# Whole fused kernel: pre-norm pooled-attention layer followed by a shared-plus-top-2 expert feed-forward, hand-scheduled over five engines with explicit semaphores

A Trainium2 kernel in raw Bass, reviewed for correctness before it was run.

## The reference

~~~python
import numpy as np
import jax
import jax.numpy as jnp
def _softmax(x, axis=-1):
    return jax.nn.softmax(x, axis=axis)
def _gelu(x):
    return jax.nn.gelu(x, approximate=True)
def _silu(x):
    return jax.nn.silu(x)
def _sigmoid(x):
    return jax.nn.sigmoid(x)
def _layernorm(x, axis=-1, eps=1e-05):
    m = jnp.mean(x, axis=axis, keepdims=True)
    v = jnp.var(x, axis=axis, keepdims=True)
    return (x - m) / jnp.sqrt(v + eps)
def _scatter_add(tgt, idx, src, axis=0):
    return tgt.at[idx].add(src)
def _segment_sum(src, seg, n):
    return jax.ops.segment_sum(src, seg, n)
kernel_name = 'mk_seq_preln_d1_jaxref_r4_123956'
def setup_inputs(seed: int=0):
    np.random.seed(seed)
    _w = jnp.asarray
    def _L0_attn_setup():
        import jax, jax.numpy as jnp
        import numpy as np
        B, S, D, H = (4, 1024, 256, 16)
        DH = D // H
        key = jax.random.key(seed)
        ks = jax.random.split(key, 6)
        std = 0.02
        return {'hidden_states': jax.random.normal(ks[0], (B, S, D), jnp.float32), 'Wq': jax.random.normal(ks[1], (D, D), jnp.float32) * std, 'bq': jnp.zeros((D,), jnp.float32), 'Wqa': jax.random.normal(ks[2], (D, H), jnp.float32) * std, 'bqa': jnp.zeros((H,), jnp.float32), 'Wk': jax.random.normal(ks[3], (D, D), jnp.float32) * std, 'bk': jnp.zeros((D,), jnp.float32), 'Wka': jax.random.normal(ks[4], (D, H), jnp.float32) * std, 'bka': jnp.zeros((H,), jnp.float32), 'Wt': jax.random.normal(ks[5], (D, D), jnp.float32) * std, 'bt': jnp.zeros((D,), jnp.float32)}
    _L0_attn_in = _L0_attn_setup()
    def _L0_ffn_setup():
        import jax, jax.numpy as jnp
        import numpy as np
        D, H, O, E, TOPK = (256, 1024, 256, 8, 2)
        B, S = (4, 256)
        key = jax.random.key(seed)
        ks = jax.random.split(key, 12)
        std = 0.02
        return {'hidden_states': jax.random.normal(ks[0], (B, S, D), dtype=jnp.float32), 'norm_weight': jnp.ones((D,), dtype=jnp.float32), 'router_w': jax.random.normal(ks[1], (E, D), dtype=jnp.float32) * std, 'sw1': jax.random.normal(ks[2], (D, H), dtype=jnp.float32) * (1.0 / np.sqrt(D)), 'sb1': jnp.zeros((H,), dtype=jnp.float32), 'sw2': jax.random.normal(ks[3], (H, O), dtype=jnp.float32) * (1.0 / np.sqrt(H)), 'sb2': jnp.zeros((O,), dtype=jnp.float32), 'ew1': jax.random.normal(ks[4], (E, D, H), dtype=jnp.float32) * (1.0 / np.sqrt(D)), 'eb1': jnp.zeros((E, H), dtype=jnp.float32), 'ew2': jax.random.normal(ks[5], (E, H, O), dtype=jnp.float32) * (1.0 / np.sqrt(H)), 'eb2': jnp.zeros((E, O), dtype=jnp.float32)}
    _L0_ffn_in = _L0_ffn_setup()
    _d = {'L0_attn_hidden_states': _L0_attn_in['hidden_states'], 'L0_attn_Wq': _L0_attn_in['Wq'], 'L0_attn_bq': _L0_attn_in['bq'], 'L0_attn_Wqa': _L0_attn_in['Wqa'], 'L0_attn_bqa': _L0_attn_in['bqa'], 'L0_attn_Wk': _L0_attn_in['Wk'], 'L0_attn_bk': _L0_attn_in['bk'], 'L0_attn_Wka': _L0_attn_in['Wka'], 'L0_attn_bka': _L0_attn_in['bka'], 'L0_attn_Wt': _L0_attn_in['Wt'], 'L0_attn_bt': _L0_attn_in['bt'], 'L0_ffn_norm_weight': _L0_ffn_in['norm_weight'], 'L0_ffn_router_w': _L0_ffn_in['router_w'], 'L0_ffn_sw1': _L0_ffn_in['sw1'], 'L0_ffn_sb1': _L0_ffn_in['sb1'], 'L0_ffn_sw2': _L0_ffn_in['sw2'], 'L0_ffn_sb2': _L0_ffn_in['sb2'], 'L0_ffn_ew1': _L0_ffn_in['ew1'], 'L0_ffn_eb1': _L0_ffn_in['eb1'], 'L0_ffn_ew2': _L0_ffn_in['ew2'], 'L0_ffn_eb2': _L0_ffn_in['eb2']}
    _x0 = _d['L0_attn_hidden_states']
    _d['L0_attn_hidden_states'] = jax.random.normal(jax.random.fold_in(jax.random.key(seed), 1), (2, 2048, 256), dtype=_x0.dtype)
    del _x0
    return _d
def reference(L0_attn_hidden_states, L0_attn_Wq, L0_attn_bq, L0_attn_Wqa, L0_attn_bqa, L0_attn_Wk, L0_attn_bk, L0_attn_Wka, L0_attn_bka, L0_attn_Wt, L0_attn_bt, L0_ffn_norm_weight, L0_ffn_router_w, L0_ffn_sw1, L0_ffn_sb1, L0_ffn_sw2, L0_ffn_sb2, L0_ffn_ew1, L0_ffn_eb1, L0_ffn_ew2, L0_ffn_eb2):
    def _L0_attn_ref(hidden_states, Wq, bq, Wqa, bqa, Wk, bk, Wka, bka, Wt, bt):
        import jax, jax.numpy as jnp
        import numpy as np
        B, S, D, H = (4, 1024, 256, 16)
        DH = D // H
        b, s, dm = hidden_states.shape
        h = bqa.shape[0]
        dh = dm // h
        scale = 1.0 / np.sqrt(dh)
        mixed_q = hidden_states @ Wq + bq
        mixed_k = hidden_states @ Wk + bk
        q_score = (mixed_q @ Wqa + bqa) * scale
        q_w = jax.nn.softmax(q_score, axis=1)
        pooled_q = jnp.einsum('bsh,bshd->bhd', q_w, mixed_q.reshape(b, s, h, dh))
        pooled_q = pooled_q.reshape(b, 1, dm)
        mixed_qk = mixed_k * pooled_q
        k_score = (mixed_qk @ Wka + bka) * scale
        k_w = jax.nn.softmax(k_score, axis=1)
        pooled_k = jnp.einsum('bsh,bshd->bhd', k_w, mixed_qk.reshape(b, s, h, dh))
        wv = pooled_k[:, None, :, :] * mixed_q.reshape(b, s, h, dh)
        wv = wv.reshape(b, s, dm)
        return wv @ Wt + bt + mixed_q
    def _L0_ffn_ref(hidden_states, norm_weight, router_w, sw1, sb1, sw2, sb2, ew1, eb1, ew2, eb2):
        import jax, jax.numpy as jnp
        import numpy as np
        D, H, O, E, TOPK = (256, 1024, 256, 8, 2)
        B, S = (4, 256)
        b, s, d = hidden_states.shape
        var = jnp.mean(jnp.square(hidden_states), axis=-1, keepdims=True)
        normed = hidden_states * jax.lax.rsqrt(var + 1e-08) * norm_weight
        shared = jnp.maximum(normed @ sw1 + sb1, 0.0) @ sw2 + sb2
        flat = normed.reshape(-1, d)
        T = flat.shape[0]
        probs = jax.nn.sigmoid(flat @ router_w.T)
        scores, idx = jax.lax.top_k(probs, TOPK)
        w = scores / (jnp.sum(scores, axis=-1, keepdims=True) + 1e-06)
        comb = jnp.zeros((T, E), dtype=flat.dtype)
        comb = comb.at[jnp.arange(T)[:, None], idx].add(w)
        h = jnp.maximum(jnp.einsum('td,edh->teh', flat, ew1) + eb1[None, :, :], 0.0)
        eo = jnp.einsum('teh,eho->teo', h, ew2) + eb2[None, :, :]
        routed = jnp.einsum('teo,te->to', eo, comb)
        return shared + routed.reshape(b, s, -1)
    x = L0_attn_hidden_states
    x = x + _L0_attn_ref(_layernorm(x, axis=-1), L0_attn_Wq, L0_attn_bq, L0_attn_Wqa, L0_attn_bqa, L0_attn_Wk, L0_attn_bk, L0_attn_Wka, L0_attn_bka, L0_attn_Wt, L0_attn_bt)
    x = x + _L0_ffn_ref(_layernorm(x, axis=-1), L0_ffn_norm_weight, L0_ffn_router_w, L0_ffn_sw1, L0_ffn_sb1, L0_ffn_sw2, L0_ffn_sb2, L0_ffn_ew1, L0_ffn_eb1, L0_ffn_ew2, L0_ffn_eb2)
    return x
_drawn_inputs = setup_inputs
def setup_inputs(seed=0):
    import zlib
    import numpy as np
    out = dict(_drawn_inputs(seed))
    spreads = {'L0_attn_bq': (0.0, 0.1),
     'L0_attn_bqa': (0.0, 2.0),
     'L0_attn_bk': (0.0, 0.624),
     'L0_attn_bka': (0.0, 2.0),
     'L0_attn_bt': (0.0, 0.1),
     'L0_ffn_norm_weight': (1.0, 0.2),
     'L0_ffn_sb1': (0.0, 0.1),
     'L0_ffn_sb2': (0.0, 0.1),
     'L0_ffn_eb1': (0.0, 0.1),
     'L0_ffn_eb2': (0.0, 0.1)}
    factors = {'L0_attn_Wqa': 47.661, 'L0_attn_Wk': 25.165, 'L0_attn_Wka': 33.281, 'L0_attn_Wt': 5.296}
    for name, (base, spread) in spreads.items():
        noise = np.random.default_rng([zlib.crc32(name.encode()), seed]).standard_normal(out[name].shape)
        drawn = base * np.exp(spread * noise) if base else spread * noise
        out[name] = jnp.asarray(drawn.astype(out[name].dtype))
    for name, factor in factors.items():
        out[name] = (out[name] * factor).astype(out[name].dtype)
    return out
~~~

## The kernel

A first version; none has passed the check yet.

The kernel keeps all 4096 tokens resident in SBUF and folds the attention weights, so that scores, pooling and output projection become a few small matmuls per batch plus one 256x256 matrix applied to the normalised tokens. LayerNorm and RMS norm are merged into one per-token scale. Tokens are then routed on chip to their top two experts, scattered into 39 blocks of 256 rows in DRAM, run through double-buffered expert weights and gathered back with their routing weights. The shared expert is computed half before and half after the routed blocks, to cover the scatter and gather traffic.

~~~python
from contextlib import ExitStack
import numpy as np
import concourse.bass as bass
from concourse import mybir
ALU = mybir.AluOpType
ACT = mybir.ActivationFunctionType
F32 = mybir.dt.float32
I32 = mybir.dt.int32
U32 = mybir.dt.uint32
X = mybir.AxisListType.X
P = 128
D, KD = 256, 2
H, MH = 1024, 8
E = 8
NH = 16
B, S = 2, 2048
T = B * S
NT = T // P
CH = 8
NC = NT // CH
BLK = 256
NB = (2 * T - E) // BLK + E
NBP = NB + 1
SH = S // BLK
W2 = KD * H
WROW = 2 * W2
EPS_LN, EPS_RMS, EPS_W = 1e-5, 1e-8, 1e-6
SCALE = float(D // NH) ** -0.5
MAXT = S * B // BLK
C_ID, C_TRI, C_ONE = 0, P, 2 * P
C_EYE = 3 * P
C_HM = C_EYE + KD * D
C_SEL = C_HM + KD * NH
C_IOTA = C_SEL + 2 * NH
C_SCAN = C_IOTA + NT * E
C_THR = C_SCAN + E * NT
C_BLK = C_THR + E * MAXT
C_HALF = C_BLK + NBP * E
C_ALL = C_HALF + NT
A_WQ, A_WK, A_WT = 0, KD * D, 2 * KD * D
A_WQT, A_WKT = 3 * KD * D, 4 * KD * D
A_WQA = 5 * KD * D
A_WKA = A_WQA + KD * 32
A_BQ = A_WKA + KD * 32
A_BK = A_BQ + KD
A_NW = A_BK + KD
A_RW = A_NW + KD
A_BQA = A_RW + KD * E
A_BKA = A_BQA + 1
A_ALL = A_BKA + 1
def build(nc, x, consts, attn, bt, wpack, b1pack, b2pack, out):
    with ExitStack() as ctx:
        def sb(name, shape, dt=F32):
            return ctx.enter_context(nc.sbuf_tensor(name, shape, dt))
        def ps(name, shape):
            return ctx.enter_context(nc.psum_tensor(name, shape, F32))
        def sem(name):
            return ctx.enter_context(nc.semaphore(name))
        xs = nc.dram_tensor("expert_in", [NB * BLK, D], F32).ap()
        ys = nc.dram_tensor("expert_out", [NB * BLK, D], F32).ap()
        x_sb = sb("x_sb", [P, NT, D])
        z_sb = sb("z_sb", [P, NT, D])
        xT = sb("xT", [P, KD, T])
        cst = sb("cst", [P, C_ALL])
        att = sb("att", [P, A_ALL])
        bt_bc = sb("bt_bc", [P, D])
        cbc = sb("cbc", [P, B, D])
        bqrep = sb("bqrep", [P, KD, P])
        stats = sb("stats", [P, NT, 6])
        ssum = sb("ssum", [P, NT])
        sdif = sb("sdif", [P, NT])
        sm2 = sb("sm2", [P, NT])
        mean = sb("mean", [P, NT])
        var = sb("var", [P, NT])
        vare = sb("vare", [P, NT])
        rstd = sb("rstd", [P, NT])
        rr = sb("rr", [P, NT])
        rr2 = sb("rr2", [P, NT])
        rr3 = sb("rr3", [P, NT])
        zscale = sb("zscale", [P, NT])
        aq = sb("aq", [P, KD, 32])
        bk_ = sb("bk_", [P, KD, B * 32])
        gk = sb("gk", [P, KD, B, 32])
        prob = sb("prob", [64, S])
        eT = sb("eT", [P, S // P, B * NH])
        pool_sb = sb("pool_sb", [P, KD, B * NH])
        dtmp = sb("dtmp", [P, KD, B, NH])
        dred = sb("dred", [P, KD, B])
        pq = sb("pq", [P, KD, B])
        pk = sb("pk", [P, KD, B])
        small = sb("small", [64, 8])
        sel = sb("sel", [64, 2 * NH])
        fold = sb("fold", [P, 2, KD, B, D])
        gt, mt = fold[:, 0], fold[:, 1]
        pr = sb("pr", [P, NT, E])
        pr2 = sb("pr2", [P, NT, E])
        ra = sb("ra", [P, NT, E])
        oh1 = sb("oh1", [P, NT, E])
        oh2 = sb("oh2", [P, NT, E])
        oh = sb("oh", [P, NT, E])
        top = sb("top", [P, 8, NT])
        tot = sb("tot", [P, E, NT])
        inc = sb("inc", [P, E, NT])
        posm = sb("posm", [P, E, NT])
        blk = sb("blk", [P, 4, E])
        thr = sb("thr", [P, E, MAXT])
        bcmp = sb("bcmp", [P, NBP, E])
        eidf = sb("eidf", [P, NBP])
        eid = sb("eid", [P, NBP], I32)
        pos = sb("pos", [P, 2, NT], U32)
        w = sb("w", [P, 2, WROW])
        b1 = sb("b1", [P, 2, MH])
        b2 = sb("b2", [P, 2, D])
        xin = sb("xin", [P, 2, 2, D])
        xt = sb("xt", [P, 2, KD, BLK])
        hid = sb("hid", [P, MH, BLK])
        yo = sb("yo", [P, 2, 2, D])
        ring = fold[:].rearrange("p a k b d -> p (a k) b d")
        psT = ps("psT", [P, 2, 512])
        psU = ps("psU", [P, 4, 512])
        psD = ps("psD", [P, 2, 512])
        ident = cst[:, C_ID:C_ID + P]
        tri = cst[:, C_TRI:C_TRI + P]
        ones = cst[:, C_ONE:C_ONE + P]
        iota = cst[:, C_IOTA:C_IOTA + NT * E].rearrange("p (t e) -> p t e", e=E)
        wq = att[:, A_WQ:A_WQ + KD * D].rearrange("p (k n) -> p k n", k=KD)
        wk = att[:, A_WK:A_WK + KD * D].rearrange("p (k n) -> p k n", k=KD)
        wt = att[:, A_WT:A_WT + KD * D].rearrange("p (k n) -> p k n", k=KD)
        wqT = att[:, A_WQT:A_WQT + KD * D].rearrange("p (k n) -> p k n", k=KD)
        wkT = att[:, A_WKT:A_WKT + KD * D].rearrange("p (k n) -> p k n", k=KD)
        wqa = att[:, A_WQA:A_WQA + KD * 32].rearrange("p (k n) -> p k n", k=KD)
        wka = att[:, A_WKA:A_WKA + KD * 32].rearrange("p (k n) -> p k n", k=KD)
        rwT = att[:, A_RW:A_RW + KD * E].rearrange("p (k n) -> p k n", k=KD)
        hm = cst[:, C_HM:C_HM + KD * NH].rearrange("p (k h) -> p k h", k=KD)
        eye = cst[:, C_EYE:C_EYE + KD * D].rearrange("p (k n) -> p k n", k=KD)
        logits = psD[:, 0, 0:NT * E]
        x_rows = x.rearrange("b (t p) d -> p (b t) d", p=P)
        out_rows = out.rearrange("b (t p) d -> p (b t) d", p=P)
        xs_rows = xs.rearrange("(n p) d -> p n d", p=P)
        ys_rows = ys.rearrange("(n p) d -> p n d", p=P)
        xs_zero = xs.rearrange("(p n) d -> p (n d)", p=P)
        ZW = NB * BLK * D // P
        x_loaded = [sem(f"x_loaded{c}") for c in range(NC)]
        cst_loaded, att_loaded, bt_loaded = sem("cst_loaded"), sem("att_loaded"), sem("bt_loaded")
        w_loaded = [sem("w_loaded0"), sem("w_loaded1")]
        b2_loaded = [sem("b2_loaded0"), sem("b2_loaded1")]
        xin_loaded = [sem("xin_loaded0"), sem("xin_loaded1")]
        y_stored = [sem("y_stored0"), sem("y_stored1")]
        zero_made, zero_filled = sem("zero_made"), sem("zero_filled")
        dve_step, pool_step = sem("dve_step"), sem("pool_step")
        var_ready, rstd_ready = sem("var_ready"), sem("rstd_ready")
        xn_ready, xnT_ps, xnT_ready = sem("xn_ready"), sem("xnT_ps"), sem("xnT_ready")
        fold_ps, fold_sb = sem("fold_ps"), sem("fold_sb")
        score_ps, bias_ready, prob_ready = sem("score_ps"), sem("bias_ready"), sem("prob_ready")
        sel_ready, probT_ps, probT_ready = sem("sel_ready"), sem("probT_ps"), sem("probT_ready")
        pooled_ps, pooled_sb = sem("pooled_ps"), sem("pooled_sb")
        headed_ps, headed_sb = sem("headed_ps"), sem("headed_sb")
        mix_ready, m_ps, m_ready = sem("mix_ready"), sem("m_ps"), sem("m_ready")
        xc_ready, proj_ps, x1_ready = sem("xc_ready"), sem("proj_ps"), sem("x1_ready")
        var2_ready, zscale_ready = sem("var2_ready"), sem("zscale_ready")
        z_ready, zT_ps, zT_ready = sem("z_ready"), sem("zT_ps"), sem("zT_ready")
        logits_ps, el_ready, onehot_ready = sem("logits_ps"), sem("el_ready"), sem("onehot_ready")
        rank_ps, routed = sem("rank_ps"), sem("routed")
        scattered = sem("scattered")
        up_ps, hid_ready, down_done, out_done = sem("up_ps"), sem("hid_ready"), sem("down_done"), sem("out_done")
        blkT_ps, blkT_ready = sem("blkT_ps"), sem("blkT_ready")
        gathered = [sem(f"gathered{r}") for r in range(4)]
        combined, out_stored = sem("combined"), sem("out_stored")
        block = ctx.enter_context(nc.Block())
        @block.sync
        def _(sp):
            for c in range(NC):
                sp.dma_start(x_sb[:, c * CH:(c + 1) * CH, :],
                             x_rows[:, c * CH:(c + 1) * CH, :]).then_inc(x_loaded[c], 16)
            sp.dma_start(w[:, 1, :], wpack[E]).then_inc(w_loaded[1], 16)
            sp.dma_start(b1[:, 1, :], b1pack[E]).then_inc(w_loaded[1], 16)
            sp.dma_start(b2[:, 1, :], b2pack[E:E + 1, :].to_broadcast([P, D])).then_inc(b2_loaded[1], 16)
            sp.wait_ge(zero_made, 1)
            flat = hid[:].rearrange("p m n -> p (m n)")
            done = 0
            while done < ZW:
                n = min(MH * BLK, ZW - done)
                sp.dma_start(xs_zero[:, done:done + n], flat[:, 0:n]).then_inc(zero_filled, 16)
                done += n
            def weights(j, s):
                e = sp.value_load(eid[0:1, bass.ds(j, 1)], min_val=0, max_val=E - 1)
                sp.dma_start(w[:, s, :], wpack[bass.ds(e, 1)].rearrange("a p n -> (a p) n")).then_inc(w_loaded[s], 16)
                sp.dma_start(b1[:, s, :], b1pack[bass.ds(e, 1)].rearrange("a p n -> (a p) n")).then_inc(w_loaded[s], 16)
                return e
            def rows(j, s):
                sp.dma_start(xin[:, s, :, :], xs_rows[:, bass.ds(2 * j, 2), :]).then_inc(xin_loaded[s], 16)
            def second_bias(e, s):
                sp.dma_start(b2[:, s, :], b2pack[bass.ds(e, 1), :].to_broadcast([P, D])).then_inc(b2_loaded[s], 16)
            def store(j, s):
                sp.dma_start(ys_rows[:, bass.ds(2 * j, 2), :], yo[:, s, :, :]).then_inc(y_stored[s], 16)
            sp.wait_ge(routed, 1)
            e0 = weights(0, 0)
            second_bias(e0, 0)
            sp.wait_ge(scattered, 16 * 2 * NT)
            rows(0, 0)
            rows(1, 1)
            sp.wait_ge(down_done, SH)
            e1 = weights(1, 1)
            sp.wait_ge(out_done, SH)
            second_bias(e1, 1)
            def step(j, s):
                sp.wait_ge(down_done, SH - 1 + j)
                e = weights(j, s)
                rows(j, s)
                sp.wait_ge(out_done, SH - 1 + j)
                second_bias(e, s)
                store(j - 2, s)
            with sp.Fori(0, (NB - 3) // 2) as i:
                step(2 * i + 2, 0)
                step(2 * i + 3, 1)
            step(NB - 1, 0)
            sp.wait_ge(down_done, SH + NB - 1)
            sp.dma_start(w[:, 1, :], wpack[E]).then_inc(w_loaded[1], 16)
            sp.dma_start(b1[:, 1, :], b1pack[E]).then_inc(w_loaded[1], 16)
            sp.wait_ge(out_done, SH + NB - 1)
            sp.dma_start(b2[:, 1, :], b2pack[E:E + 1, :].to_broadcast([P, D])).then_inc(b2_loaded[1], 16)
            store(NB - 2, 1)
            sp.wait_ge(out_done, SH + NB)
            store(NB - 1, 0)
            with sp.Fori(0, SH) as i:
                for b in range(B):
                    sp.wait_ge(combined, 4 * i + 2 * b + 2)
                    sp.dma_start(out_rows[:, bass.ds(2 * i + b * (NT // B), 2), :],
                                 x_sb[:, bass.ds(2 * i + b * (NT // B), 2), :]).then_inc(out_stored, 16)
            sp.wait_ge(out_stored, 16 * 2 * SH)
        @block.gpsimd
        def _(pool):
            nc.gpsimd.memset(hid[:], 0.0).then_inc(zero_made, 1)
            count = [0]
            def link(ins):
                count[0] += 1
                ins.then_inc(pool_step, 1)
                pool.wait_ge(pool_step, count[0])
            half = cst[:, C_HALF:C_HALF + CH]
            pool.wait_ge(cst_loaded, 16)
            for c in range(NC):
                a, z = c * CH, (c + 1) * CH
                pool.wait_ge(var_ready, c + 1)
                nc.gpsimd.tensor_tensor(rstd[:, a:z], vare[:, a:z], half, ALU.pow).then_inc(rstd_ready, 1)
            pool.wait_ge(m_ready, 2)
            pool.wait_ge(xn_ready, NT)
            for t in range(NT):
                nc.gpsimd.tensor_tensor(x_sb[:, t, :], x_sb[:, t, :], cbc[:, t // (NT // B), :],
                                        ALU.add).then_inc(xc_ready, 1)
            for c in range(NC):
                a, z = c * CH, (c + 1) * CH
                pool.wait_ge(var2_ready, c + 1)
                link(nc.gpsimd.tensor_tensor(rr[:, a:z], vare[:, a:z], half, ALU.pow))
                link(nc.gpsimd.tensor_tensor(rr2[:, a:z], rr[:, a:z], rr[:, a:z], ALU.mult))
                link(nc.gpsimd.tensor_tensor(rr2[:, a:z], rr2[:, a:z], var[:, a:z], ALU.mult))
                link(nc.gpsimd.tensor_scalar(rr2[:, a:z], rr2[:, a:z], EPS_RMS, None, ALU.add))
                link(nc.gpsimd.tensor_tensor(rr3[:, a:z], rr2[:, a:z], half, ALU.pow))
                nc.gpsimd.tensor_tensor(zscale[:, a:z], rr3[:, a:z], rr[:, a:z], ALU.mult).then_inc(zscale_ready, 1)
            pool.wait_ge(zero_filled, 16 * (-(-ZW // (MH * BLK))))
            pool.wait_ge(routed, 1)
            for t in range(NT):
                for k in range(2):
                    nc.gpsimd.indirect_dma_start(
                        xs, bass.IndirectOffsetOnAxis(pos[:, k, t:t + 1], 0), z_sb[:, t, :], None
                    ).then_inc(scattered, 16)
            pool.wait_ge(y_stored[0], 16 * ((NB + 1) // 2))
            pool.wait_ge(y_stored[1], 16 * (NB // 2))
            for n in range(NT):
                i, q = divmod(n, 4)
                t = 2 * i + q % 2 + (q // 2) * (NT // B)
                if n >= 4:
                    pool.wait_ge(combined, n - 3)
                for k in range(2):
                    nc.gpsimd.indirect_dma_start(
                        ring[:, q, k, :], None, ys, bass.IndirectOffsetOnAxis(pos[:, k, t:t + 1], 0)
                    ).then_inc(gathered[q], 16)
        @block.tensor
        def _(pe):
            mm = nc.tensor.matmul
            pe.wait_ge(att_loaded, 16)
            pe.wait_ge(cst_loaded, 16)
            for k in range(KD):
                for n in range(KD):
                    mm(psD[:, 1, 32 * k:32 * k + 32], wqT[:, n, k * P:(k + 1) * P], wqa[:, n, :],
                       start=(n == 0), stop=(n == KD - 1))
            for b in range(B):
                for n in range(KD):
                    last = mm(psD[32 * b:32 * b + 32, 1, 64:65], wqa[:, n, :], att[:, A_BQ + n:A_BQ + n + 1],
                              start=(n == 0), stop=(n == KD - 1))
            last.then_inc(fold_ps, 1)
            for q in range(NT // 2):
                pe.wait_ge(xn_ready, 2 * q + 2)
                if q >= 2:
                    pe.wait_ge(xnT_ready, q - 1)
                for tt in range(2):
                    for k in range(KD):
                        last = nc.tensor.transpose(psT[:, q % 2, k * 256 + tt * P:k * 256 + (tt + 1) * P],
                                                   z_sb[:, 2 * q + tt, k * P:(k + 1) * P], ident)
                last.then_inc(xnT_ps, 1)
            def scores(lhs):
                for g in range(4):
                    for b in range(B):
                        for k in range(KD):
                            last = mm(psU[32 * b:32 * b + 32, g, :], lhs(k, b),
                                      xT[:, k, b * S + g * 512:b * S + (g + 1) * 512],
                                      start=(k == 0), stop=(k == KD - 1))
                last.then_inc(score_ps, 1)
            def pool_tokens(r):
                pe.wait_ge(prob_ready, r + 1)
                pe.wait_ge(sel_ready, r + 1)
                for i in range(S // P):
                    last = mm(psD[:, 0, 32 * i:32 * i + 32], prob[:, i * P:(i + 1) * P], sel[:, :],
                              start=True, stop=True)
                last.then_inc(probT_ps, 1)
                pe.wait_ge(probT_ready, r + 1)
                for k in range(KD):
                    for b in range(B):
                        o = 128 + k * B * NH + b * NH
                        for i in range(S // P):
                            last = mm(psD[:, 1, o:o + NH], z_sb[:, b * (S // P) + i, k * P:(k + 1) * P],
                                      eT[:, i, b * NH:(b + 1) * NH], start=(i == 0), stop=(i == S // P - 1))
                last.then_inc(pooled_ps, 1)
                pe.wait_ge(pooled_sb, r + 1)
                wmat = (wq, wk)[r]
                for n in range(KD):
                    for k in range(KD):
                        last = mm(psD[:, 1, 256 + 32 * n:288 + 32 * n], wmat[:, k, n * P:(n + 1) * P],
                                  pool_sb[:, k, :], start=(k == 0), stop=(k == KD - 1))
                last.then_inc(headed_ps, 1)
            pe.wait_ge(fold_sb, 1)
            pe.wait_ge(xnT_ready, NT // 2)
            scores(lambda k, b: aq[:, k, :])
            pool_tokens(0)
            pe.wait_ge(headed_sb, 1)
            for k in range(KD):
                for n in range(KD):
                    mm(psD[:, 1, 64 * k:64 * k + 64], wkT[:, n, k * P:(k + 1) * P],
                       gk[:, n, :, :].rearrange("p b h -> p (b h)"), start=(n == 0), stop=(n == KD - 1))
            for b in range(B):
                for n in range(KD):
                    last = mm(psD[32 * b:32 * b + 32, 1, 384:385], gk[:, n, b, :], att[:, A_BK + n:A_BK + n + 1],
                              start=(n == 0), stop=(n == KD - 1))
            last.then_inc(fold_ps, 1)
            pe.wait_ge(fold_sb, 2)
            scores(lambda k, b: bk_[:, k, 32 * b:32 * b + 32])
            pool_tokens(1)
            pe.wait_ge(mix_ready, 1)
            for b in range(B):
                for k in range(KD):
                    for n in range(KD):
                        mm(psT[:, b, k * D:(k + 1) * D], wqT[:, n, k * P:(k + 1) * P], gt[:, n, b, :],
                           start=(n == 0), stop=(n == KD - 1))
                for n in range(KD):
                    last = mm(psD[:, 1, b * D:(b + 1) * D], bqrep[:, n, :], gt[:, n, b, :],
                              start=(n == 0), stop=(n == KD - 1))
            last.then_inc(m_ps, 1)
            pe.wait_ge(m_ready, 1)
            def project(q):
                if q >= 4:
                    pe.wait_ge(x1_ready, q - 3)
                for tt in range(2):
                    t = 2 * q + tt
                    for k in range(KD):
                        last = mm(psU[:, q % 4, tt * D:(tt + 1) * D], xT[:, k, t * P:(t + 1) * P],
                                  mt[:, k, t // (NT // B), :], start=(k == 0), stop=(k == KD - 1))
                last.then_inc(proj_ps, 1)
            def turn_z(q):
                pe.wait_ge(z_ready, 2 * q + 2)
                if q >= 2:
                    pe.wait_ge(zT_ready, q - 1)
                for tt in range(2):
                    for k in range(KD):
                        last = nc.tensor.transpose(psT[:, q % 2, k * 256 + tt * P:k * 256 + (tt + 1) * P],
                                                   z_sb[:, 2 * q + tt, k * P:(k + 1) * P], ident)
                last.then_inc(zT_ps, 1)
            def router(q):
                pe.wait_ge(zT_ready, q + 1)
                for t in (2 * q, 2 * q + 1):
                    for k in range(KD):
                        last = mm(logits[:, t * E:(t + 1) * E], xT[:, k, t * P:(t + 1) * P], rwT[:, k, :],
                                  start=(k == 0), stop=(k == KD - 1))
                return last
            QC = CH // 2
            for c in range(NC + 1):
                if c < NC:
                    for q in range(c * QC, (c + 1) * QC):
                        project(q)
                if c >= 1:
                    for q in range((c - 1) * QC, c * QC):
                        turn_z(q)
                        if q >= 1:
                            router(q - 1)
            router(NT // 2 - 1).then_inc(logits_ps, 1)
            pe.wait_ge(onehot_ready, 1)
            ohf = oh[:].rearrange("p t e -> p (t e)")
            mm(psT[:, 0, 0:NT * E], tri, ohf, start=True, stop=True)
            mm(psT[:, 0, NT * E:2 * NT * E], ones, ohf, start=True, stop=True).then_inc(rank_ps, 1)
            def up(s, moving):
                for m in range(MH):
                    for k in range(KD):
                        last = mm(psU[:, m // 2, (m % 2) * BLK:(m % 2 + 1) * BLK],
                                  w[:, s, k * H + m * P:k * H + (m + 1) * P], moving(k),
                                  start=(k == 0), stop=(k == KD - 1))
                    last.then_inc(up_ps, 1)
            def down(g, s, bank, first=False):
                if not first:
                    pe.wait_ge(out_done, g - 1)
                for half in range(2):
                    for c in range(MH):
                        if half == 0:
                            pe.wait_ge(hid_ready, g * MH + c + 1)
                        last = mm(psD[:, bank, half * D:(half + 1) * D],
                                  hid[:, c, half * P:(half + 1) * P],
                                  w[:, s, W2 + c * D:W2 + (c + 1) * D], start=(c == 0), stop=(c == MH - 1))
                last.then_inc(down_done, 1)
            def shared(i, g, bank, first=False):
                up(1, lambda k: xT[:, k, bass.ds(i * BLK, BLK)])
                down(g, 1, bank, first)
            pe.wait_ge(w_loaded[1], 32)
            shared(0, 0, 0, True)
            shared(1, 1, 1, True)
            with pe.Fori(1, SH // 2) as i:
                shared(2 * i, 2 * i, 0)
                shared(2 * i + 1, 2 * i + 1, 1)
            def turn_block(j, s, uses):
                pe.wait_ge(xin_loaded[s], 16 * uses)
                for half in range(2):
                    for k in range(KD):
                        last = nc.tensor.transpose(psT[:, s, k * BLK + half * P:k * BLK + (half + 1) * P],
                                                   xin[:, s, half, k * P:(k + 1) * P], ident)
                last.then_inc(blkT_ps, 1)
            def expert(j, s, uses, next_uses):
                pe.wait_ge(blkT_ready, j + 1)
                pe.wait_ge(w_loaded[s], 32 * uses)
                up(s, lambda k: xt[:, s, k, :])
                if next_uses is not None:
                    turn_block(j + 1, 1 - s, next_uses)
                down(SH + j, s, s)
            turn_block(0, 0, 1)
            with pe.Fori(0, NB // 2) as i:
                expert(2 * i, 0, i + 1, i + 1)
                expert(2 * i + 1, 1, i + 2, i + 2)
            expert(NB - 1, 0, NB // 2 + 1, None)
            pe.wait_ge(w_loaded[1], 32 * (NB // 2 + 2))
            with pe.Fori(0, SH // 2) as i:
                shared(2 * i + SH, 2 * i + SH + NB, 1)
                shared(2 * i + SH + 1, 2 * i + SH + NB + 1, 0)
        @block.scalar
        def _(act):
            act.dma_start(att[:, :], attn).then_inc(att_loaded, 16)
            act.dma_start(cst[:, :], consts).then_inc(cst_loaded, 16)
            act.dma_start(bt_bc[:, :], bt.to_broadcast([P, D])).then_inc(bt_loaded, 16)
            copy = ACT.Copy
            for q in range(NT // 2):
                act.wait_ge(xnT_ps, q + 1)
                nc.scalar.activation(xT[:, :, q * 256:(q + 1) * 256],
                                     psT[:, q % 2, :].rearrange("p (k n) -> p k n", k=KD), copy).then_inc(xnT_ready, 1)
            for r in range(2):
                act.wait_ge(bias_ready, r + 1)
                nc.scalar.activation(prob[:, :], psU[0:64, :, :].rearrange("p g n -> p (g n)"), ACT.Exp,
                                     bias=small[:, 4:5], scale=SCALE,
                                     accum_out=small[:, 5:6]).then_inc(prob_ready, 1)
                act.wait_ge(probT_ps, r + 1)
                nc.scalar.activation(eT[:].rearrange("p i h -> p (i h)"), psD[:, 0, :], copy).then_inc(probT_ready, 1)
                act.wait_ge(pooled_ps, r + 1)
                nc.scalar.activation(pool_sb[:].rearrange("p k h -> p (k h)"), psD[:, 1, 128:192],
                                     copy).then_inc(pooled_sb, 1)
            act.wait_ge(m_ps, 1)
            for b in range(B):
                last = nc.scalar.activation(mt[:, :, b, :], psT[:, b, :].rearrange("p (k n) -> p k n", k=KD), copy)
            last.then_inc(m_ready, 1)
            for q in range(NT // 2):
                act.wait_ge(zT_ps, q + 1)
                for k in range(KD):
                    last = nc.scalar.activation(xT[:, k, q * 256:(q + 1) * 256], psT[:, q % 2, k * 256:(k + 1) * 256],
                                                copy, scale=att[:, A_NW + k:A_NW + k + 1])
                last.then_inc(zT_ready, 1)
            act.wait_ge(logits_ps, 1)
            nc.scalar.activation(pr[:].rearrange("p t e -> p (t e)"), logits, ACT.Exp, scale=-1.0).then_inc(el_ready, 1)
            def relus(g, s):
                for m in range(MH):
                    act.wait_ge(up_ps, g * MH + m + 1)
                    nc.scalar.activation(hid[:, m, :], psU[:, m // 2, (m % 2) * BLK:(m % 2 + 1) * BLK], ACT.Relu,
                                         bias=b1[:, s, m:m + 1]).then_inc(hid_ready, 1)
            def block_rows(j, s):
                act.wait_ge(blkT_ps, j + 1)
                for k in range(KD):
                    last = nc.scalar.activation(xt[:, s, k, :], psT[:, s, k * BLK:(k + 1) * BLK], copy,
                                                scale=att[:, A_NW + k:A_NW + k + 1])
                last.then_inc(blkT_ready, 1)
            act.wait_ge(zero_filled, 16 * (-(-ZW // (MH * BLK))))
            with act.Fori(0, SH) as i:
                relus(i, 1)
            block_rows(0, 0)
            with act.Fori(0, NB // 2) as i:
                relus(2 * i + SH, 0)
                block_rows(2 * i + 1, 1)
                relus(2 * i + SH + 1, 1)
                block_rows(2 * i + 2, 0)
            relus(SH + NB - 1, 0)
            with act.Fori(0, SH) as i:
                relus(i + SH + NB, 1)
        @block.vector
        def _(dve):
            count = [0]
            def link(ins):
                count[0] += 1
                ins.then_inc(dve_step, 1)
                dve.wait_ge(dve_step, count[0])
            V = nc.vector
            def moments(c, eps, ready):
                a, z = c * CH, (c + 1) * CH
                st = stats[:, a:z, :]
                V.tensor_tensor(ssum[:, a:z], st[:, :, 1], st[:, :, 4], ALU.add)
                V.tensor_tensor(sm2[:, a:z], st[:, :, 2], st[:, :, 5], ALU.add)
                link(V.tensor_tensor(sdif[:, a:z], st[:, :, 1], st[:, :, 4], ALU.subtract))
                V.tensor_scalar(mean[:, a:z], ssum[:, a:z], 0.5, None, ALU.mult)
                V.tensor_scalar(sm2[:, a:z], sm2[:, a:z], 1.0 / D, None, ALU.mult)
                link(V.scalar_tensor_tensor(sdif[:, a:z], sdif[:, a:z], 0.25, sdif[:, a:z], ALU.mult, ALU.mult))
                link(V.tensor_tensor(var[:, a:z], sdif[:, a:z], sm2[:, a:z], ALU.add))
                V.tensor_scalar(vare[:, a:z], var[:, a:z], eps, None, ALU.add).then_inc(ready, 1)
            def normalise(c):
                dve.wait_ge(rstd_ready, c + 1)
                for t in range(c * CH, (c + 1) * CH):
                    V.tensor_scalar(z_sb[:, t, :], x_sb[:, t, :], mean[:, t:t + 1], rstd[:, t:t + 1],
                                    ALU.subtract, ALU.mult).then_inc(xn_ready, 1)
            for c in range(NC):
                dve.wait_ge(x_loaded[c], 16)
                for t in range(c * CH, (c + 1) * CH):
                    last = V.bn_stats(stats[:, t, :], x_sb[:, t, :])
                link(last)
                moments(c, EPS_LN, var_ready)
                if c >= 1:
                    normalise(c - 1)
            dve.wait_ge(fold_ps, 1)
            V.tensor_copy(aq[:].rearrange("p k h -> p (k h)"), psD[:, 1, 0:64])
            V.tensor_tensor(small[:, 0:1], psD[0:64, 1, 64:65], att[0:64, A_BQA:A_BQA + 1],
                            ALU.add).then_inc(fold_sb, 1)
            normalise(NC - 1)
            dve.wait_ge(bt_loaded, 16)
            for n in range(KD):
                V.tensor_scalar(bqrep[:, n, :], ones, att[:, A_BQ + n:A_BQ + n + 1], None, ALU.mult)
            def softmax(r):
                dve.wait_ge(score_ps, r + 1)
                link(V.tensor_reduce(small[:, 1:2], psU[0:64, :, :].rearrange("p g n -> p (g n)"), X, ALU.max))
                link(V.tensor_tensor(small[:, 2:3], small[:, 1:2], small[:, 0:1], ALU.add))
                link(V.tensor_tensor(small[:, 3:4], small[:, 0:1], small[:, 2:3], ALU.subtract))
                V.tensor_scalar(small[:, 4:5], small[:, 3:4], SCALE, None, ALU.mult).then_inc(bias_ready, 1)
                dve.wait_ge(prob_ready, r + 1)
                link(V.reciprocal(small[:, 6:7], small[:, 5:6]))
                V.tensor_scalar(sel[:, :], cst[0:64, C_SEL:C_SEL + 2 * NH], small[:, 6:7], None,
                                ALU.mult).then_inc(sel_ready, 1)
            def heads(r):
                dve.wait_ge(headed_ps, r + 1)
                for n in range(KD):
                    src = psD[:, 1, 256 + 32 * n:288 + 32 * n].rearrange("p (b h) -> p b h", b=B)
                    last = V.tensor_tensor(dtmp[:, n, :, :], src, hm[:, n:n + 1, :].to_broadcast([P, B, NH]), ALU.mult)
                link(last)
                link(V.tensor_reduce(dred[:], dtmp[:], X, ALU.add))
            softmax(0)
            heads(0)
            for n in range(KD):
                last = V.tensor_scalar(pq[:, n, :], dred[:, n, :], att[:, A_BQ + n:A_BQ + n + 1], None, ALU.add)
            link(last)
            for n in range(KD):
                for b in range(B):
                    last = V.tensor_scalar(gk[:, n, b, :], wka[:, n, :], pq[:, n, b:b + 1], None, ALU.mult)
            last.then_inc(headed_sb, 1)
            dve.wait_ge(fold_ps, 2)
            V.tensor_copy(bk_[:].rearrange("p k h -> p (k h)"), psD[:, 1, 0:128])
            V.tensor_tensor(small[:, 0:1], psD[0:64, 1, 384:385], att[0:64, A_BKA:A_BKA + 1],
                            ALU.add).then_inc(fold_sb, 1)
            dve.wait_ge(fold_sb, 2)
            softmax(1)
            heads(1)
            for n in range(KD):
                last = V.tensor_scalar(dred[:, n, :], dred[:, n, :], att[:, A_BK + n:A_BK + n + 1], None, ALU.add)
            link(last)
            link(V.tensor_tensor(pk[:], dred[:], pq[:], ALU.mult))
            for n in range(KD):
                for b in range(B):
                    last = V.scalar_tensor_tensor(gt[:, n, b, :], wt[:, n, :], pk[:, n, b:b + 1], eye[:, n, :],
                                                  ALU.mult, ALU.add)
            last.then_inc(mix_ready, 1)
            dve.wait_ge(m_ps, 1)
            for b in range(B):
                last = V.tensor_tensor(cbc[:, b, :], psD[:, 1, b * D:(b + 1) * D], bt_bc[:, :], ALU.add)
            last.then_inc(m_ready, 1)
            QC = CH // 2
            for c in range(NC + 1):
                if c < NC:
                    for q in range(c * QC, (c + 1) * QC):
                        dve.wait_ge(proj_ps, q + 1)
                        dve.wait_ge(xc_ready, 2 * q + 2)
                        pair = x_sb[:, 2 * q:2 * q + 2, :]
                        V.tensor_tensor(pair, psU[:, q % 4, :].rearrange("p (t n) -> p t n", t=2), pair,
                                        ALU.add).then_inc(x1_ready, 1)
                        dve.wait_ge(x1_ready, q + 1)
                        for t in (2 * q, 2 * q + 1):
                            last = V.bn_stats(stats[:, t, :], x_sb[:, t, :])
                    link(last)
                    moments(c, EPS_LN, var2_ready)
                if c >= 1:
                    dve.wait_ge(zscale_ready, c)
                    for t in range((c - 1) * CH, c * CH):
                        V.tensor_scalar(z_sb[:, t, :], x_sb[:, t, :], mean[:, t:t + 1], zscale[:, t:t + 1],
                                        ALU.subtract, ALU.mult).then_inc(z_ready, 1)
            def over_e(ap):
                return ap.rearrange("p (t o) -> p t o", o=1).to_broadcast([P, NT, E])
            def flat(tensor):
                return tensor[:].rearrange("p t e -> p (t e)")
            dve.wait_ge(el_ready, 1)
            link(V.tensor_scalar(flat(pr), flat(pr), 1.0, None, ALU.add))
            link(V.reciprocal(flat(pr), flat(pr)))
            def best(src, row, onehot):
                link(V.tensor_reduce(top[:, row, :], src[:], X, ALU.max))
                link(V.tensor_tensor(ra[:], src[:], over_e(top[:, row, :]), ALU.is_equal))
                link(V.scalar_tensor_tensor(flat(ra), flat(ra), -float(E), iota.rearrange("p t e -> p (t e)"),
                                            ALU.mult, ALU.add))
                link(V.tensor_reduce(top[:, row + 1, :], ra[:], X, ALU.min))
                link(V.tensor_scalar(top[:, row + 1, :], top[:, row + 1, :], float(E), None, ALU.add))
                link(V.tensor_tensor(onehot[:], iota, over_e(top[:, row + 1, :]), ALU.is_equal))
            best(pr, 0, oh1)
            link(V.scalar_tensor_tensor(flat(pr2), flat(oh1), -2.0, flat(pr), ALU.mult, ALU.add))
            best(pr2, 2, oh2)
            V.tensor_tensor(flat(oh), flat(oh1), flat(oh2), ALU.add).then_inc(onehot_ready, 1)
            link(V.tensor_tensor(top[:, 4, :], top[:, 0, :], top[:, 2, :], ALU.add))
            link(V.tensor_scalar(top[:, 4, :], top[:, 4, :], EPS_W, None, ALU.add))
            link(V.reciprocal(top[:, 5, :], top[:, 4, :]))
            V.tensor_tensor(top[:, 6, :], top[:, 0, :], top[:, 5, :], ALU.mult)
            link(V.tensor_tensor(top[:, 7, :], top[:, 2, :], top[:, 5, :], ALU.mult))
            dve.wait_ge(rank_ps, 1)
            link(V.tensor_copy(tot[:], psT[:, 0, NT * E:2 * NT * E].rearrange("p (t e) -> p e t", e=E)))
            link(V.tensor_tensor_scan(inc[:].rearrange("p e t -> p (e t)"), cst[:, C_SCAN:C_SCAN + E * NT],
                                      tot[:].rearrange("p e t -> p (e t)"), 0.0, ALU.mult, ALU.add))
            link(V.tensor_tensor(thr[:], inc[:, :, NT - 1:NT].to_broadcast([P, E, MAXT]),
                                 cst[:, C_THR:C_THR + E * MAXT].rearrange("p (e m) -> p e m", e=E), ALU.is_gt))
            link(V.tensor_reduce(blk[:, 0, :], thr[:], X, ALU.add))
            link(V.tensor_tensor_scan(blk[:, 1, :], ones[:, 0:E], blk[:, 0, :], 0.0, ALU.mult, ALU.add))
            link(V.tensor_tensor(blk[:, 2, :], blk[:, 1, :], blk[:, 0, :], ALU.subtract))
            link(V.tensor_scalar(blk[:, 3, :], blk[:, 2, :], float(BLK), None, ALU.mult))
            link(V.tensor_tensor(posm[:], inc[:], tot[:], ALU.subtract))
            link(V.tensor_tensor(posm[:], posm[:], psT[:, 0, 0:NT * E].rearrange("p (t e) -> p e t", e=E), ALU.add))
            link(V.tensor_tensor(posm[:], posm[:],
                                 blk[:, 3, :].rearrange("p (e o) -> p e o", o=1).to_broadcast([P, E, NT]), ALU.add))
            for k, (onehot, prod) in enumerate(((oh1, ra), (oh2, pr2))):
                link(V.tensor_tensor(prod[:], onehot[:], posm[:].rearrange("p e t -> p t e"), ALU.mult))
                link(V.tensor_reduce(top[:, 4 + k, :], prod[:], X, ALU.add))
                V.tensor_copy(pos[:, k, :], top[:, 4 + k, :])
            link(V.tensor_tensor(bcmp[:], cst[:, C_BLK:C_BLK + NBP * E].rearrange("p (n e) -> p n e", e=E),
                                 blk[:, 1:2, :].to_broadcast([P, NBP, E]), ALU.is_ge))
            link(V.tensor_reduce(eidf[:], bcmp[:], X, ALU.add))
            link(V.tensor_scalar(eidf[:], eidf[:], float(E - 1), None, ALU.min))
            V.tensor_copy(eid[:], eidf[:]).then_inc(routed, 1)
            def shared_out(i, g, bank, base):
                dve.wait_ge(down_done, g + 1)
                pair = x_sb[:, bass.ds(2 * i + base, 2), :]
                V.tensor_tensor(pair, psD[:, bank, :].rearrange("p (t n) -> p t n", t=2), pair,
                                ALU.add).then_inc(out_done, 1)
                dve.wait_ge(out_done, g + 1)
                return V.tensor_tensor(pair, pair, b2[:, 1:2, :].to_broadcast([P, 2, D]), ALU.add)
            dve.wait_ge(b2_loaded[1], 16)
            with dve.Fori(0, SH // 2) as i:
                shared_out(2 * i, 2 * i, 0, 0)
                shared_out(2 * i + 1, 2 * i + 1, 1, 0)
            def expert_out(j, s, stored, loads):
                dve.wait_ge(down_done, SH + j + 1)
                if stored is not None:
                    dve.wait_ge(y_stored[s], 16 * stored)
                dve.wait_ge(b2_loaded[s], 16 * loads)
                V.tensor_tensor(yo[:, s, :, :], psD[:, s, :].rearrange("p (t n) -> p t n", t=2),
                                b2[:, s:s + 1, :].to_broadcast([P, 2, D]), ALU.add).then_inc(out_done, 1)
            expert_out(0, 0, None, 1)
            expert_out(1, 1, None, 2)
            with dve.Fori(1, NB // 2) as i:
                expert_out(2 * i, 0, i, i + 1)
                expert_out(2 * i + 1, 1, i, i + 2)
            expert_out(NB - 1, 0, NB // 2, NB // 2 + 1)
            def combine(t, q, i, n):
                dve.wait_ge(gathered[q], 32 * i + 32)
                row = x_sb[:, bass.ds(t, 1), :].rearrange("p a d -> p (a d)")
                link_c(V.scalar_tensor_tensor(row, ring[:, q, 0, :], top[:, 6, bass.ds(t, 1)], row,
                                              ALU.mult, ALU.add), n)
                V.scalar_tensor_tensor(row, ring[:, q, 1, :], top[:, 7, bass.ds(t, 1)], row,
                                       ALU.mult, ALU.add).then_inc(combined, 1)
            base = count[0]
            def link_c(ins, n):
                ins.then_inc(dve_step, 1)
                dve.wait_ge(dve_step, base + n + 1)
            dve.wait_ge(b2_loaded[1], 16 * (NB // 2 + 2))
            with dve.Fori(0, SH // 2) as ii:
                for h in range(2):
                    i = 2 * ii + h
                    combine(2 * i, 0, i, 5 * i)
                    combine(2 * i + 1, 1, i, 5 * i + 1)
                    link_c(shared_out(i, i + SH + NB, 1 - h, NT // B), 5 * i + 2)
                    combine(2 * i + NT // B, 2, i, 5 * i + 3)
                    combine(2 * i + 1 + NT // B, 3, i, 5 * i + 4)
def constants():
    c = np.zeros((P, C_ALL), np.float32)
    p = np.arange(P)
    c[:, C_ID:C_ID + P] = np.eye(P)
    c[:, C_TRI:C_TRI + P] = p[:, None] < p[None, :]
    c[:, C_ONE:C_ONE + P] = 1
    c[:, C_EYE:C_EYE + KD * D] = np.eye(D).reshape(KD, P, D).transpose(1, 0, 2).reshape(P, KD * D)
    feature = np.arange(KD)[None, :, None] * P + p[:, None, None]
    c[:, C_HM:C_HM + KD * NH] = (feature // (D // NH) == np.arange(NH)).reshape(P, KD * NH)
    for b in range(B):
        for h in range(NH):
            c[32 * b + h, C_SEL + NH * b + h] = 1
    c[:, C_IOTA:C_IOTA + NT * E] = np.tile(np.arange(E), NT)
    c[:, C_SCAN:C_SCAN + E * NT] = np.tile(np.arange(NT) > 0, E)
    c[:, C_THR:C_THR + E * MAXT] = np.tile(np.arange(MAXT) * BLK, E)
    c[:, C_BLK:C_BLK + NBP * E] = np.repeat(np.arange(NBP), E)
    c[:, C_HALF:C_HALF + NT] = -0.5
    return c
def rows_first(m):
    return np.ascontiguousarray(m.reshape(KD, P, -1).transpose(1, 0, 2).reshape(P, -1))
def kernel(**inputs):
    import concourse.bacc as bacc
    from concourse.bass_utils import run_bass_kernel_spmd
    a = {k: np.asarray(v) for k, v in inputs.items()}
    A, F = "L0_attn_", "L0_ffn_"
    heads = lambda m: np.concatenate([m, np.zeros((D, 32 - NH), np.float32)], 1)
    head_bias = lambda v: np.concatenate([v, np.zeros(16, np.float32)] * 2 + [np.zeros(64, np.float32)])[:, None]
    attn = np.concatenate([
        rows_first(a[A + "Wq"]), rows_first(a[A + "Wk"]), rows_first(a[A + "Wt"]),
        rows_first(a[A + "Wq"].T), rows_first(a[A + "Wk"].T),
        rows_first(heads(a[A + "Wqa"])), rows_first(heads(a[A + "Wka"])),
        rows_first(a[A + "bq"]), rows_first(a[A + "bk"]), rows_first(a[F + "norm_weight"]),
        rows_first(a[F + "router_w"].T), head_bias(a[A + "bqa"]), head_bias(a[A + "bka"])], 1)
    w1 = np.concatenate([a[F + "ew1"], a[F + "sw1"][None]])
    w2 = np.concatenate([a[F + "ew2"], a[F + "sw2"][None]])
    w1 = w1.reshape(E + 1, KD, P, H).transpose(0, 2, 1, 3).reshape(E + 1, P, W2)
    w2 = w2.reshape(E + 1, MH, P, D).transpose(0, 2, 1, 3).reshape(E + 1, P, W2)
    arrays = {
        "x": a[A + "hidden_states"],
        "consts": constants(),
        "attn": attn,
        "bt": a[A + "bt"][None],
        "wpack": np.concatenate([w1, w2], 2),
        "b1pack": np.concatenate([a[F + "eb1"], a[F + "sb1"][None]]).reshape(E + 1, MH, P).transpose(0, 2, 1),
        "b2pack": np.concatenate([a[F + "eb2"], a[F + "sb2"][None]]),
    }
    nc = bacc.Bacc("TRN2", target_bir_lowering=False, num_devices=1)
    feeds, args = {}, []
    for name, v in arrays.items():
        v = np.ascontiguousarray(v)
        feeds["in_" + name] = v
        args.append(nc.dram_tensor("in_" + name, v.shape, mybir.dt.from_np(v.dtype), kind="ExternalInput").ap())
    out = nc.dram_tensor("out", (B, S, D), F32, kind="ExternalOutput").ap()
    build(nc, *args, out)
    return run_bass_kernel_spmd(nc, [feeds], core_ids=[0]).results[0]["out"]
~~~

## The check

The check is the build for the chip, then a run in the instruction-level simulator with its race detector on. The run must end, and the outputs must be finite and agree with the reference within bounds. The ways it can end:

A. it passes
B. a data race: two accesses to the same memory (SBUF, PSUM or DRAM) that nothing orders, a PSUM bank conflict among them
C. a semaphore race: a wait that different increments can meet, or an increment or clear that is not ordered with a wait and can change what the wait sees
D. deadlock or hang: instructions wait on each other for ever, whether the build finds the cycle, the simulator stops, or the run times out
E. NaN or inf turns up in an output or on the way
F. wrong values: finite, but they differ from the reference by more than the check allows
G. a read of memory that was never written or still holds another tile's data, or an access out of bounds
H. the build refuses the kernel: no space, an operand or instruction that the hardware rules do not allow, or a check of the builder such as low-precision accumulation
I. the chip stops the program with an error

## The review, before the run

**Space.** The SBUF tensors add up to 211,760 bytes per partition. The Trainium skill (SBUF) leaves about 208 KiB, so they fit with about 1.2 KB spare. PSUM is 2 + 4 + 2 = 8 banks, exactly full. About 65 semaphores are used.

**Least trusted: `m_ready`.** Two engines raise it.
- ACT adds one after both `mt[:, :, b, :]` copies. DVE adds one after both `cbc` adds. Both start from `m_ps >= 1`, and nothing orders one against the other.
- Pool waits for `m_ready, 2`, which is sound. PE executes `pe.wait_ge(m_ready, 1)` and then `project(0)`, which reads `mt`. Either increment can satisfy that wait, but only ACT's means that `mt` is written.
- ACT moves two 512-column operands (about 570 ns each) and DVE two 256-column ones (about 390 ns each), so DVE probably arrives first.
- `project(0)` to `project(3)` have no other guard. From `project(4)` on, `x1_ready` implies `xc_ready`, hence `m_ready` at 2.
- Values may still come out right, since the b=0 copy finishes early. The wait remains ambiguous, and the `mt` read is unordered with ACT's write.

**Later doubts.**
- `shared_out` raises `out_done` on its first add, and its second add then reads `b2[:, 1:2, :]`. SP does `sp.wait_ge(out_done, SH)` and `second_bias(e1, 1)`, which overwrites `b2[:, 1, :]`. DVE's last bias read is not covered: a write-after-read race.
- In `up`, tiles m=0 and m=1 share a psU bank. `up_ps` releases ACT to read the first half while PE writes the second. The Trainium skill (PSUM) counts this as a collision even at disjoint columns.
- Both come well after the attention phase.

**Counts that close.**
- `zero_filled`: ZW = 19,968, so 10 DMAs and a wait for 160. `scattered`: 64 DMAs, wait 1024.
- `w_loaded[1]`: shared, 19 experts, shared = 21 pairs; PE waits for 32*21. `w_loaded[0]`: 20 pairs, wait 32*20.
- `b2_loaded[1]`: 21 loads, wait 16*21. `y_stored`: 20 and 19.
- `up_ps` and `hid_ready` follow g = 0..54 in the same order on PE and ACT.
- psD parity holds through 8 shared, 39 expert and 8 shared groups. `out_done >= g-1` covers group g-2.
- `combined` counts 4i+q, matching the gather order; ring slot reuse waits for n-3. `link_c` makes five increments per i.

**Reuse found ordered.**
- psT in both transpose passes is guarded by `xnT_ready` and `zT_ready`. Its turn from `mt` source to `turn_z` is ordered through `z_ready`, which descends from `m_ready` at 2.
- `hid` is rewritten only after the next `up`, which PE issues behind the previous `down`.
- `w`, `b1` and `xin` are reloaded after the `down_done` of block j-2.
- The zero source `hid` is protected by ACT's `zero_filled` wait.
- DVE chains through `small`, `sm2`, `top` and `posm`, and Pool's through `rr2`, are linked.

**No deadlock found.** `step(j)` needs only block j-2. In the projection loop, PE runs one chunk ahead of `turn_z`.

**Values.**
- The folded products match the reference: Wq·Wqa, Wk·diag(pq)·Wka, and Wq·(diag(pk)Wt + I) with bq and bt in `cbc`.
- Variance from the even and odd halves is right. `zscale` equals the merged LayerNorm and RMS factor.
- Ranks use an exclusive triangle plus tile prefixes. The block total is at most 39, and 16 thresholds cover 4096 tokens.
- Padded heads hold zero scores and zero `sel` rows, so they stay finite.
- `expert_in` is fully zeroed before the scatter.

**Rules.** No Pool instruction touches PSUM, and no DVE operation takes two PSUM tensors. Matmul widths are at most 512.

The earliest fault on the timeline is the two-source wait on `m_ready`. It should be reported as a semaphore race, with a plain data race next most likely.

A 3%, B 25%, C 61%, D 2%, E 1%, F 1%, G 1%, H 5%, I 1%

Forecast: C

## The result

The version failed with a semaphore race.

~~~text
SemaphoreRace: PE (I-1159) waits for semaphore $138 m_ready >= 1, which can be met by DVE (I-2504) (incremented it to 1) and also by Activation (I-2072) (incremented it to 2): on hardware the wait may pass after either.
~~~

## The repair

A later version passed the same check. Against the failing version:

~~~diff
--- before.py
+++ after.py
@@ -155,7 +155,7 @@
         sel_ready, probT_ps, probT_ready = sem("sel_ready"), sem("probT_ps"), sem("probT_ready")
         pooled_ps, pooled_sb = sem("pooled_ps"), sem("pooled_sb")
         headed_ps, headed_sb = sem("headed_ps"), sem("headed_sb")
-        mix_ready, m_ps, m_ready = sem("mix_ready"), sem("m_ps"), sem("m_ready")
+        mix_ready, m_ps, m_ready, cbc_ready = sem("mix_ready"), sem("m_ps"), sem("m_ready"), sem("cbc_ready")
         xc_ready, proj_ps, x1_ready = sem("xc_ready"), sem("proj_ps"), sem("x1_ready")
         var2_ready, zscale_ready = sem("var2_ready"), sem("zscale_ready")
         z_ready, zT_ps, zT_ready = sem("z_ready"), sem("zT_ps"), sem("zT_ready")
@@ -164,6 +164,7 @@
         scattered = sem("scattered")
         up_ps, hid_ready, down_done, out_done = sem("up_ps"), sem("hid_ready"), sem("down_done"), sem("out_done")
         blkT_ps, blkT_ready = sem("blkT_ps"), sem("blkT_ready")
+        bias_added = sem("bias_added")
         gathered = [sem(f"gathered{r}") for r in range(4)]
         combined, out_stored = sem("combined"), sem("out_stored")
         block = ctx.enter_context(nc.Block())
@@ -201,7 +202,7 @@
             rows(1, 1)
             sp.wait_ge(down_done, SH)
             e1 = weights(1, 1)
-            sp.wait_ge(out_done, SH)
+            sp.wait_ge(bias_added, SH)
             second_bias(e1, 1)
             def step(j, s):
                 sp.wait_ge(down_done, SH - 1 + j)
@@ -242,7 +243,7 @@
                 a, z = c * CH, (c + 1) * CH
                 pool.wait_ge(var_ready, c + 1)
                 nc.gpsimd.tensor_tensor(rstd[:, a:z], vare[:, a:z], half, ALU.pow).then_inc(rstd_ready, 1)
-            pool.wait_ge(m_ready, 2)
+            pool.wait_ge(cbc_ready, 1)
             pool.wait_ge(xn_ready, NT)
             for t in range(NT):
                 nc.gpsimd.tensor_tensor(x_sb[:, t, :], x_sb[:, t, :], cbc[:, t // (NT // B), :],
@@ -401,7 +402,8 @@
                         last = mm(psU[:, m // 2, (m % 2) * BLK:(m % 2 + 1) * BLK],
                                   w[:, s, k * H + m * P:k * H + (m + 1) * P], moving(k),
                                   start=(k == 0), stop=(k == KD - 1))
-                    last.then_inc(up_ps, 1)
+                    if m % 2:
+                        last.then_inc(up_ps, 1)
             def down(g, s, bank, first=False):
                 if not first:
                     pe.wait_ge(out_done, g - 1)
@@ -479,7 +481,8 @@
             nc.scalar.activation(pr[:].rearrange("p t e -> p (t e)"), logits, ACT.Exp, scale=-1.0).then_inc(el_ready, 1)
             def relus(g, s):
                 for m in range(MH):
-                    act.wait_ge(up_ps, g * MH + m + 1)
+                    if m % 2 == 0:
+                        act.wait_ge(up_ps, g * (MH // 2) + m // 2 + 1)
                     nc.scalar.activation(hid[:, m, :], psU[:, m // 2, (m % 2) * BLK:(m % 2 + 1) * BLK], ACT.Relu,
                                          bias=b1[:, s, m:m + 1]).then_inc(hid_ready, 1)
             def block_rows(j, s):
@@ -585,7 +588,7 @@
             dve.wait_ge(m_ps, 1)
             for b in range(B):
                 last = V.tensor_tensor(cbc[:, b, :], psD[:, 1, b * D:(b + 1) * D], bt_bc[:, :], ALU.add)
-            last.then_inc(m_ready, 1)
+            last.then_inc(cbc_ready, 1)
             QC = CH // 2
             for c in range(NC + 1):
                 if c < NC:
@@ -661,8 +664,8 @@
                 return V.tensor_tensor(pair, pair, b2[:, 1:2, :].to_broadcast([P, 2, D]), ALU.add)
             dve.wait_ge(b2_loaded[1], 16)
             with dve.Fori(0, SH // 2) as i:
-                shared_out(2 * i, 2 * i, 0, 0)
-                shared_out(2 * i + 1, 2 * i + 1, 1, 0)
+                shared_out(2 * i, 2 * i, 0, 0).then_inc(bias_added, 1)
+                shared_out(2 * i + 1, 2 * i + 1, 1, 0).then_inc(bias_added, 1)
             def expert_out(j, s, stored, loads):
                 dve.wait_ge(down_done, SH + j + 1)
                 if stored is not None:
~~~

## Which parts matter

Each of these was run through the same check:

- the repair without its part at lines 204 to 245 (from `sp.wait_ge(out_done, SH)`) of the failing version: deadlocked ("DeadlockException: Deadlock detected! / simulate(): machine quiescent with 55 timeline(s) still parked — deadlock: /   core 0 I-1176: parked on DeviceAcquire { device: Engine { engine: PE, component: WAIT_STAGE }, role: OTHER, parts: DeviceParts { mask: 65535, mode: 0 } }")
- the repair without its part at lines 404 to 404 (from `last.then_inc(up_ps, 1)`) of the failing version: failed with a data race ("PsumBankConflict: PSUM bank conflict (core 0): Activation READ(psU) and the earlier PE WRITE(psU) both use PSUM bank 2, partitions 0-31, and nothing orders them: the earlier instruction is PE instruction #490 and engine Activation is only synchronized with PE instructions through #488. Two engines may not access one 2048-byte PSUM bank within the same 32-partition quadrant at the same time, reads included and whether or not their bytes overlap (here partitions 0-127 on PE and 0-127 on Activation): the bank is one single-ported RAM per partition and the h")
- the repair without its part at lines 482 to 482 (from `act.wait_ge(up_ps, g * MH + m + 1)`) of the failing version: deadlocked ("DeadlockException: Deadlock detected! / simulate(): machine quiescent with 41 timeline(s) still parked — deadlock: /   core 0 I-100: parked on SemWait { wait: SyncWait { sync_type: semaphore, id: 156, ant_name: Some("down_done"), wait_mode: sem_ge_imm, wait_value: Some(8), wait_reg: None }, receive_overhead_ns: 0 }")
- only the part of the repair at lines 158 to 158 (from `mix_ready, m_ps, m_ready = sem("mix_ready"), sem("m_ps"), sem("m_ready`) of the failing version: failed with a semaphore race, as before
- only the part of the repair at lines 167 to 167 (from `gathered = [sem(f"gathered{r}") for r in range(4)]`) of the failing version: failed with a semaphore race, as before
- only the part of the repair at lines 404 to 404 (from `last.then_inc(up_ps, 1)`) of the failing version: failed with a semaphore race, as before

## Why

**The fault.** `m_ready` has two producers. ACT raises it after its copies into `mt`: `last.then_inc(m_ready, 1)` follows the `nc.scalar.activation(mt[:, :, b, :], ...)` loop. DVE raises it with the same statement after the `cbc` adds. Both engines start from `m_ps >= 1`, and nothing orders one behind the other.

Pool's `pool.wait_ge(m_ready, 2)` needs both increments, so it is unambiguous. PE's `pe.wait_ge(m_ready, 1)` needs only one, and then `project(0)` reads `mt`. Only ACT's increment says that `mt` is written. In the run DVE brought the count to 1 and ACT brought it to 2. PE could therefore have passed on the increment that says nothing about `mt`, and this is what the tool reports.

The exposed reads are those of `project(0)` to `project(3)`. From `project(4)` on, PE waits for `x1_ready`. That follows DVE's wait for `xc_ready`, which Pool raises only after `m_ready` reaches 2. The exposed projections cover tokens of batch 0 only, so they read only `mt[:, :, 0, :]`.

**What removes it.** Three edits work together:
- the declaration of `cbc_ready`;
- DVE's `last.then_inc(cbc_ready, 1)`;
- Pool's `pool.wait_ge(cbc_ready, 1)`.

PE's wait is unchanged, but now only ACT can meet it. This is a cure: the count names one event, and Pool waits for the buffer it reads. The declaration alone fails with the semaphore race as before. DVE's edit was not run alone or left out alone.

Pool's edit is needed once DVE's is made. Without lines 204 to 245 the run deadlocks. In code order, Pool stands at `pool.wait_ge(m_ready, 2)`, ahead of its `x_sb` adds, and the count now stops at 1. DVE, past its `cbc_ready` increment, waits for `xc_ready` from those adds. PE, after `project(3)`, needs `x1_ready` from DVE.

**What belongs to other faults.** The `up_ps` edits cure a PSUM conflict that this failure hid.
- Without line 404 the checker reports bank 2, the first psU bank. PE issues 486 matmuls and transposes before the shared expert. So #488 ends tile m=0 of the first group and #490 ends tile m=1, in the same bank. ACT's first wait, `up_ps >= 1`, is the same number in the failing version, so that version carried this conflict too.
- Line 482 must change with it. Without it, the first group's `up` raises `up_ps` only to 4. ACT at m=4 waits for 5, which only the next group's `up` can raise. PE reaches that `up` only after the first group's `down`, where it waits for `hid_ready` 5 from ACT. SP is then shown parked on `down_done` 8.
- Line 404 alone leaves the semaphore race.

The `bias_added` edits address a third matter. `out_done` rises on the first add of `shared_out`, before the second add reads `b2[:, 1:2, :]`, which SP overwrites after `sp.wait_ge(out_done, SH)`. The declaration of `bias_added` alone leaves the semaphore race on `m_ready`.

**Not settled.** Line 204 was removed only together with Pool's wait, and that run deadlocked first, so no run isolates the `b2` overwrite. Raising PE's wait to `m_ready >= 2` should also end this message, not run; it would leave the psU conflict.

## On a chip

It can do harm on a chip, but only if ACT's batch-0 copy into `mt` is late: PE could then multiply by an unwritten `mt` and give wrong values for the first 1024 tokens, with no error from the semaphore. By the Trainium skill's cycle table for PSUM sources (VectorE), that copy takes about 570 ns against about 780 ns for DVE's two adds, so nominal timing favours correct values in these projections; the psU conflict is a separate hazard. No chip run is shown.

## The review in hindsight

The review forecast C and named the exact wait. The deciding step was to list every engine that raises `m_ready` and set that beside each wait's threshold: "Pool waits for `m_ready, 2`, which is sound", while for PE's wait of 1 "Either increment can satisfy that wait". Its timing estimate, that DVE probably arrives first, agrees with the order in the tool's message.

It also placed the fault correctly ahead of its two later doubts. The psU sharing between m=0 and m=1 was confirmed by the run without line 404. The `b2` overwrite was changed in the repair but isolated by no run. No real flaw shows in the parts that the runs test.

## What to carry to other kernels

For each semaphore, list every instruction that raises it and check each wait against that list. If two unordered engines raise it, a wait for less than their total can pass on the wrong one. A separate semaphore per event removes this ambiguity, but every wait that counted the moved increment must change with it, or it can block for ever, as Pool's wait for 2 did here; PE's wait for 1 could stay. Likewise, when increments are made rarer, rescale every threshold on that semaphore; and check that no other engine's access to a PSUM reader's bank and quadrant, at any columns, can overlap the read.
